# A change to a kernel

A Trainium2 kernel in raw Bass. Each change is traced through the code before it is run; then its result is given, and at the end why.

## The inputs

From the reference program:

~~~python
kernel_name = 'mk_macaron_d1_jaxref_r8_3c3bdf'
~~~

The reference program's inputs, by name, type and shape:

~~~text
L0_attn_x: float32 [1, 1024, 256]
L0_attn_Wq: float32 [256, 256]
L0_attn_bq: float32 [256]
L0_attn_Wk: float32 [256, 64]
L0_attn_bk: float32 [64]
L0_attn_Wv: float32 [256, 64]
L0_attn_bv: float32 [64]
L0_attn_Wo: float32 [256, 256]
L0_attn_bo: float32 [256]
L0_ffn_gate_w: float32 [16, 256]
L0_ffn_sgate_w: float32 [1, 256]
L0_ffn_w13: float32 [16, 352, 256]
L0_ffn_w2: float32 [16, 256, 176]
L0_ffn_shared_gate_up_w: float32 [1408, 256]
L0_ffn_shared_down_w: float32 [256, 704]
~~~

## The kernel

This version passes the check below. Parts that the changes do not touch are left out, as marked.

~~~python
import concourse.bass as bass
from concourse import mybir
from contextlib import ExitStack
F32, F16, BF16, I32 = mybir.dt.float32, mybir.dt.float16, mybir.dt.bfloat16, mybir.dt.int32
ALU, ACT, AX = mybir.AluOpType, mybir.ActivationFunctionType, mybir.AxisListType
P = 128
T, D = 1024, 256
TT = T // P
KC = D // P
NE, FE, FS = 16, 176, 704
TOPK = 4
FEXP = NE * FE
MX = FEXP // P
MT = -(-(FEXP + FS) // P)
# ... lines 15 to 21 stand in the diff
OFF_A, OFF_B = 2 * WGU, 2 * WGU + 2 * D
NST = 4
CAP = T + P
XR = D + NE + 2
NG_E = 4
# ... lines 27 to 31 left out
NP = TT // 2
NH, NKV, HD = 32, 8, 8
GQ = NH // NKV
QW, KW = NH * HD, NKV * HD
QKV = QW + 2 * KW
ROW = 32
# ... lines 38 to 40 left out
WS = 64.0
NEG = -1.0e30
SCALE = HD ** -0.5
RING = 3
ORDER = (0, 1, 3, 4, 7, 6, 5, 2)
# ... lines 46 to 51 left out
NROT = 4
LN_TILES = (TPC, 2)
LOW_POOL = (0, 1, 2, 3, 4, 5)
# ... lines 55 to 58 left out
    first, rest, out = min(t + 1, 4), max(t - 3, 0), []
# ... lines 60 to 65 left out
    PE, DVE, ACTE, POOL = range(4)
# ... lines 67 to 155 left out
    at = [[0] * 4 for _ in streams]
    def start(i, engine):
        e, j, cost, after, _ = queue[i][engine][at[i][engine]]
# ... lines 159 to 163 left out
        after = [a for a in after if a[1] >= 0]
# ... lines 165 to 180 left out
        _, i, engine, begin = min(ready)
        e, j, cost, _, final = queue[i][engine][at[i][engine]]
# ... lines 183 to 197 left out
    jobs = [("S", s) for s in range(NS)]
    for g, pairs in enumerate(((0, 2, 4), (6, 8, 10), (12, 14, 16), (18, 20))):
# ... lines 200 to 209 left out
def build(nc, x_in, w_in, gate_in, qkvo_in, bias_in, rope_in, ident_in, mask_in, out):
    ctx = ExitStack()
    with ctx:
        def sb(name, shape, dt):
            return ctx.enter_context(nc.sbuf_tensor(name, shape, dt))
        def sem(name):
            return ctx.enter_context(nc.semaphore(name))
# ... lines 217 to 223 stand in the diff
        W_ex = sb("W_ex", [P, NE, WE_N], F16)
        gate_f = sb("gate_f", [P, KC, NG], F32)
        gate_h = sb("gate_h", [P, 2, KC, NG], F16)
# ... lines 227 to 234 left out
        R2 = sb("R2", [P, 4096], F32)
        xn = R1[:, 0:2048].rearrange("p (t d) -> p t d", t=TT)
# ... lines 237 to 245 left out
        xgT = R2[:, 0:512].bitcast(F16).rearrange("p (s n) -> p s n", s=2)
        hTe = R2[:, 512:896].bitcast(F16).rearrange("p (s n) -> p s n", s=2)
        h_hl = R2[:, 896:1280].bitcast(F16).rearrange("p (s a n) -> p s a n", s=2, a=2)
        sg_e = R2[:, 1280:1632].rearrange("p (s n) -> p s n", s=2)
        h_e = R2[:, 1632:1984].rearrange("p (s n) -> p s n", s=2)
        y_sb = R2[:, 2048:3072].rearrange("p (s n) -> p s n", s=4)
# ... lines 252 to 262 stand in the diff
        kT = sb("kT", [P, NKV, T], F16)
        stage = kT[:, :, :].rearrange("p g n -> p (g n)").bitcast(F32).rearrange("p (s n) -> p s n", s=NST)
# ... lines 265 to 271 left out
        pad_f = pad_sb[:, :]
        rot_a = sb("rot_a", [P, NROT, QW + KW], F32)
        maskf = rot_a[:, 0, 0:2 * P].rearrange("p (a n) -> p a n", a=2)
        rot_b = sb("rot_b", [P, QW + KW], F32)
# ... lines 276 to 294 stand in the diff
        st = sb("st", [P, TT, 6], F32)
        mv = sb("mv", [P, TT, 2], F32)
# ... lines 297 to 306 left out
        rest = sb("rest", [P, TT, NE + TOPK], F32)
        coef = sb("coef", [P, 4], F32)
        coef_of = sb("coef_of", [P, NE], F32)
        ones = sb("ones", [P, P], F16)
# ... lines 311 to 317 stand in the diff
        s_w = [sem(f"s_w{i}") for i in range(NST)]
        s_dve = sem("s_dve")
        s_pool = sem("s_pool")
        s_iota = sem("s_iota")
        s_whi = sem("s_whi")
        s_wlo = sem("s_wlo")
# ... lines 324 to 339 left out
        s_slot = sem("s_slot")
        s_tab = sem("s_tab")
        s_pad_src = sem("s_pad_src")
        s_tab_p = sem("s_tab_p")
        s_zero = [sem(f"s_zero{f}") for f in range(2)]
        s_token = sem("s_token")
        s_coef = sem("s_coef")
        s_scat = [sem(f"s_scat{i}") for i in range(TOPK)]
        s_pad = sem("s_pad")
        s_gu = [sem(f"s_gu{c}") for c in range(NC)]
        s_sg = [sem(f"s_sg{c}") for c in range(NC)]
        s_v = [sem(f"s_v{c}") for c in range(NC)]
        s_hhi = [sem(f"s_hhi{c}") for c in range(NC)]
# ... lines 353 to 358 stand in the diff
        s_gue = sem("s_gue")
        s_sge = sem("s_sge")
# ... lines 361 to 365 left out
        s_ye = sem("s_ye")
        s_ysb = sem("s_ysb")
        s_add = [sem(f"s_add{i}") for i in range(2)]
# ... lines 369 to 388 left out
        jobs = staging_jobs()
# ... lines 390 to 397 left out
        x_bank, gu_bank, h_bank, y_bank = bank[2:4], bank[0:2], bank[4:6], bank[6:8]
# ... lines 399 to 413 left out
        def tile_rows(n, kind):
            s = n % NX
            rows, first = {F32: (row_f, early_f), F16: (row_h, early_h), I32: (row_i, early_i)}[kind]
            return first[:, s, :] if s < TOPK - 1 else rows[:, n % 8, :]
        def adds_up_to(n):
            return 16 * (n // 2 + 1)
        def loads_up_to(j):
            return j // NST + 1
        def job_parts(j, part):
            kind, i = jobs[j]
            src = stage[:, j % NST, :]
            if kind == "S":
                return [(W_sh[:, part, i, :], src[:, 0:WC])]
            if kind == "Q":
                return [(qkvo_h[:, part, i, :], src[:, 0:QKV + D])]
            if kind == "V":
                return [(bias_h[0:1, part, :], src[0:1, 0:QKV + D])]
            if kind == "P":
                out = []
                for half in range(2):
                    tile = src[:, half * 2 * D:(half + 1) * 2 * D].rearrange("p (u k n) -> p k u n", u=2, k=KC)
                    for e, f, c, n in expert_spans(i + half):
                        to = W_ex[:, e, part * WGU:(part + 1) * WGU].rearrange("p (k u f) -> p k u f", k=KC, u=2)
                        out += [(to[:, k, :, f:f + n], tile[:, k, :, c:c + n]) for k in range(KC)]
                return out
            off = OFF_A if kind == "A" else OFF_B
            at = [(0, P)] if kind == "A" else [(0, 64)] if part else [(0, 64), (64, FB)]
# ... lines 441 to 451 stand in the diff
            kind, i = jobs[j]
            to, done = stage[:, j % NST, :], s_w[j % NST]
            if kind == "S":
                eng.dma_start(to[:, 0:WC], w_in[MX + i]).then_inc(done, 16)
            elif kind == "Q":
                eng.dma_start(to[:, 0:QKV + D], qkvo_in[:, i, :]).then_inc(done, 16)
# ... lines 458 to 470 left out
        def _(sp):
            def load_tokens(f, s):
                n = f * NX + s
                if s == 0:
                    sp.wait_ge(s_tab, f + 1)
                    sp.wait_ge(s_pad, 16 * (NE * (f + 1) + 1))
                if s < TOPK:
                    sp.wait_ge(s_scat[TOPK - 1 - s], 16 * TT * (f + 1))
# ... lines 479 to 486 stand in the diff
                    sp.dma_start(xg_dram[NE * CAP:NE * CAP + P, :], pad_f).then_inc(s_pad, 16)
# ... lines 488 to 503 stand in the diff
                    for a in range(2):
                        rows = acc_dram[f][a][g * 2 * P:(g + 1) * 2 * P, :].rearrange("(t p) d -> p t d", p=P)
                        sp.dma_start(acc[:, a, 2 * g:2 * g + 2, :], rows).then_inc(s_acc[g], 16)
            xv = x_in.rearrange("(t p) d -> t p d", p=P)
            for t in range(TT):
                sp.dma_start(x_res[:, t, :], xv[t]).then_inc(s_x[t], 16)
# ... lines 510 to 516 left out
            sp.dma_start(maskf, mask_in).then_inc(s_late, 16)
            sp.dma_start(rope[:], rope_in).then_inc(s_late, 16)
            fill_pads(0)
            ov = out.rearrange("(t p) d -> p t d", p=P)
# ... lines 521 to 532 stand in the diff
                pair = slice(2 * g, 2 * g + 2)
                sp.wait_ge(s_comb, NP + g + 1)
                sp.dma_start(ov[:, pair, :], x_res[:, pair, :]).then_inc(s_out, 16)
            sp.wait_ge(s_out, 16 * NP)
        @block.gpsimd
        def _(pool):
            def constants():
                nc.gpsimd.iota(e_row[:], pattern=[[CAP, NE]], base=1, channel_multiplier=0,
# ... lines 541 to 565 stand in the diff
            def pad_rows():
                nc.gpsimd.memset(pad_f[:, 0:D + NE], 0.0)
                nc.gpsimd.iota(pad_f[:, D + NE:XR].bitcast(I32), pattern=[[0, XR - D - NE]], base=T,
                               channel_multiplier=1).then_inc(s_pad_src, 1)
# ... lines 570 to 580 left out
            def scatter(f):
# ... lines 582 to 585 left out
                for k in reversed(range(TOPK)):
                    for t in range(TT):
                        nc.gpsimd.indirect_dma_start(
                            xg_dram, bass.IndirectOffsetOnAxis(ap=slot[:, t, k:k + 1], axis=0),
                            row_f[:, t, :], None).then_inc(s_scat[k], 16)
            def add_up(f, s):
# ... lines 592 to 608 stand in the diff
            low_parts(1)
            for _, p in pool_events:
                pool.wait_ge(s_xh, 2 * TT + p + 1)
                nc.gpsimd.tensor_tensor(x_hl[:, ORDER[p], 1, :], xn[:, ORDER[p], :], x_hl[:, ORDER[p], 0, :],
                                        ALU.subtract).then_inc(s_xl[0], 1)
# ... lines 614 to 619 left out
        def _(act):
            def weights_high(j):
                act.wait_ge(s_w[j % NST], 16 * loads_up_to(j))
                parts = job_parts(j, 0)
                for to, src in parts:
# ... lines 625 to 631 stand in the diff
                    act.wait_ge(s_var, LN_BASE[r] + g + 1)
                    part = slice(g * LN_TILES[r], (g + 1) * LN_TILES[r])
                    nc.scalar.activation(sd[:, part], mv[:, part, 1], ACT.Sqrt).then_inc(s_sd, 1)
                def high_part(t):
                    act.wait_ge(s_xn, r * TT + t + 1)
                    nc.scalar.activation(x_hl[:, t, 0, :], xn[:, t, :], ACT.Copy).then_inc(s_xh, 1)
# ... lines 638 to 678 left out
            def silu_expert(n):
# ... lines 680 to 682 left out
                nc.scalar.activation(sg_e[:, n % 2, :], gu_bank[n % 2][:, 0:FE], ACT.Silu,
                                     scale=1.0 / WS).then_inc(s_sge, 1)
            def high_expert(n):
# ... lines 686 to 688 left out
                nc.scalar.activation(h_hl[:, n % 2, 0, 0:FE], h_e[:, n % 2, :], ACT.Copy).then_inc(s_hhie, 1)
# ... lines 690 to 696 stand in the diff
                        silu(f, s, c)
# ... lines 698 to 775 left out
        def _(dve):
            chain = [0]
            def link(ins):
                chain[0] += 1
                ins.then_inc(s_dve, 1)
                dve.wait_ge(s_dve, chain[0])
# ... lines 782 to 836 left out
            def router(f):
# ... lines 838 to 859 left out
                ins = nc.vector.tensor_scalar(sel[:, 0:TT, :], rest[:, :, 0:NE], 0.0, None, ALU.is_lt)
                ins.then_inc(s_sel, 1)
                dve.wait_ge(s_sel, f + 1)
# ... lines 863 to 873 stand in the diff
                ins.then_inc(s_rank_read, 1)
# ... lines 875 to 915 stand in the diff
                    ins = nc.vector.scalar_tensor_tensor(out=to, in0=src, scalar=WS, in1=hi, op0=ALU.mult,
                                                         op1=ALU.subtract)
                ins.then_inc(s_wlo, 1)
            def gated(f, s, c):
                n, rows = f * NS + s, FR if s == NS - 1 else P
# ... lines 921 to 943 left out
            def hidden_out(n):
                dve.wait_ge(s_hp, n + 1)
                if n >= 2:
                    dve.wait_ge(s_ye, n - 1)
                nc.vector.tensor_copy(hTe[:, n % 2, :], h_bank[n % 2][:, 0:192].bitcast(F16)).then_inc(s_hTe, 1)
            def low_expert(n):
                dve.wait_ge(s_hhie, n + 1)
                nc.vector.tensor_tensor(h_hl[:, n % 2, 1, 0:FE], h_e[:, n % 2, :], h_hl[:, n % 2, 0, 0:FE],
# ... lines 952 to 958 stand in the diff
            def result_out(n):
                dve.wait_ge(s_ye, n + 1)
                dve.wait_ge(s_coef, n + 1)
                if n >= 4:
# ... lines 963 to 968 stand in the diff
                link(nc.vector.tensor_tensor(x_res[:, pair, :], x_res[:, pair, :], acc[:, 0, pair, :], ALU.add))
                nc.vector.tensor_tensor(x_res[:, pair, :], x_res[:, pair, :], acc[:, 1, pair, :],
                                        ALU.add).then_inc(s_comb, 1)
            def ffn(f):
                router(f)
                for s in range(NS):
                    for c in range(NC):
                        gated(f, s, c)
                        if (s, c) == (0, 0):
# ... lines 978 to 984 stand in the diff
                    if s == 1:
# ... lines 986 to 993 left out
                for s in range(NX + 2):
# ... lines 995 to 1002 left out
                    if s >= 2:
# ... lines 1004 to 1009 stand in the diff
            nc.vector.scalar_tensor_tensor(out=gate_h[:, 1], in0=gate_f[:], scalar=WS, in1=gate_h[:, 0],
                                           op0=ALU.mult, op1=ALU.subtract).then_inc(s_glo, 1)
# ... lines 1012 to 1127 left out
        def _(pe):
            def split_product(o, stat, mov, k_parts, first=True, last=True, **kw):
                n = 0
                for k in range(k_parts):
                    for a, b in ((0, 0), (0, 1), (1, 0)):
                        ins = nc.tensor.matmul(o, stat(a, k), mov(b, k), start=first and n == 0,
                                               stop=last and n == 3 * k_parts - 1, **kw)
                        n += 1
                return ins
# ... lines 1137 to 1160 left out
            def down(f, s, c):
                rows = FR if s == NS - 1 else P
                pe.wait_ge(s_hlo[c], f * NS + s + 1)
                for t in range(c * TPC, (c + 1) * TPC):
                    o = bank[4 + t // 2][:, (t % 2) * D:(t % 2 + 1) * D]
                    ins = split_product(o, lambda a, k: hT[0:rows, a, s % 2, t * P:(t + 1) * P],
                                        lambda b, k: W_sh[0:rows, b, s, 2 * D:3 * D], 1,
# ... lines 1168 to 1174 stand in the diff
                for q in range(2 * KC):
# ... lines 1176 to 1193 stand in the diff
                if n >= 2:
                    pe.wait_ge(s_hTe, n - 1)
# ... lines 1196 to 1202 left out
            def expert_down(f, s, e):
                n = f * NX + s
# ... lines 1205 to 1220 stand in the diff
                                     lambda b, k: gate_h[:, b, k, :], KC)
            def ffn(f):
# ... lines 1223 to 1251 left out
                pe.wait_ge(s_tab, f + 1)
                expert = {}
                for s in range(-1, NX + 2):
                    n = f * NX + s
# ... lines 1256 to 1262 stand in the diff
                            pe.wait_ge(s_shared, (f + 1) * TT)
                        expert_down(f, s - 2, expert.pop(s - 2))
# ... lines 1265 to 1271 left out
            def project(t, to):
                pe.wait_ge(s_xT, TT + t + 1)
                for part in range(2):
                    nc.tensor.matmul(to[:, 0:QKV], ones[0:1, :], bias_h[0:1, part, 0:QKV], start=part == 0, stop=False)
# ... lines 1276 to 1282 stand in the diff
            for e in events[2:]:
                kind, t = e[0], e[1]
# ... lines 1285 to 1418 left out
        full = np.zeros((MT * P, D), f32)
# ... lines 1420 to 1438 left out
    after = np.triu(np.full((P, P), NEG, f32), 1)
# ... lines 1440 to 1448 left out
~~~

## The check

Each version is built for the chip and then run in the instruction-level simulator with its race detector on. The run must end, and the outputs must be finite and agree with the reference within bounds. A version can fail by a data race, a semaphore race, a deadlock, NaN or inf, wrong values, a read of memory that it has not written, or a refusal by the build. The simulator fills memory that was never written with NaN and refuses most reads of bytes that still belong to an earlier tile.

## Change 1, to the kernel above

~~~diff
--- before.py
+++ after.py
@@ -15,7 +15,10 @@
 FR = FEXP + FS - (MT - 1) * P
 assert 2 * FR == P
 NS = MT - MX
-NX = T * 4 // P + NE - 1
+HALF = P // 2
+NX = (T * 4 + NE * HALF) // P
+HALVES_AT = tuple(range(4, 4 + 2 * NE, 4))
+FAR = float(1 << 15)
 FB = FE - P
 WGU = 2 * KC * FE
 WE_N = 2 * WGU + 4 * D
@@ -217,7 +220,8 @@
         psum = ctx.enter_context(nc.psum_tensor("psum", [P, 8 * 512], F32))
         bank = [psum[:, 512 * i:512 * (i + 1)] for i in range(8)]
         xg_dram = nc.dram_tensor("xg_dram", (NE * CAP + P, XR), F32).ap()
-        acc_dram = [[nc.dram_tensor(f"acc_dram{f}{a}", (T + P, D), F32).ap() for a in range(2)] for f in range(2)]
+        acc_dram = [[nc.dram_tensor(f"acc_dram{f}{a}", ((2 - a) * (T + P), D), F32).ap() for a in range(2)]
+                    for f in range(2)]
         x_res = sb("x_res", [P, TT, D], F32)
         xT = sb("xT", [P, 2, KC, T], F16)
         W_sh = sb("W_sh", [P, 2, NS, WC], F16)
@@ -252,11 +256,21 @@
         rank = R2[:, 3072:3216]
         key = R2[:, 3216:3344].rearrange("p (t e) -> p t e", t=TT)
         key8 = R2[:, 3472:3536].rearrange("p (t k) -> p t k", t=TT)
+        far = R2[:, 3344:3472].rearrange("p (t e) -> p t e", t=TT)
+        far8 = R2[:, 3536:3568].rearrange("p (t k) -> p t k", t=TT)
         sel = R2[:, 3600:3672].bitcast(F16).rearrange("p (t e) -> p t e", t=TT + 1)
         over = R2[:, 3672:3800].rearrange("p (e j) -> p e j", j=TT)
         tiles_e = R2[:, 3800:3816]
         ends = R2[:, 3816:3832]
         starts = R2[:, 3832:3848]
+        full = R2[:, 3848:3864]
+        limit = R2[:, 3864:3880]
+        halves = R2[:, 3880:3896]
+        half_ends = R2[:, 3896:3912]
+        flag = R2[:, 3912:3920]
+        no_flag = R2[:, 3920:3928]
+        pairs = R2[:, 3928:3929]
+        number = R2[:, 3936:3936 + NX]
         qaug = R2[:, :].bitcast(F16).rearrange("p (t h r) -> p t h r", t=TT, r=ROW)
         acc = R2[:, :].rearrange("p (a t d) -> p a t d", a=2, t=TT)
         prob = R1[:, 0:4096].rearrange("p (s g n) -> p s g n", s=2, g=GLO)
@@ -276,19 +290,22 @@
         qTs = sb("qTs", [P, 2 * GHI * GQ * P + 4 * GQ * P], F16)
         qT1 = qTs[:, 0:2048].rearrange("p (s a n) -> p s a n", s=2, a=GHI * GQ)
         qT2 = qTs[:, 2048:4096].rearrange("p (s j n) -> p s j n", s=4, j=GQ)
-        past = qTs[:, 0:2 * (NX + 1) * NE].bitcast(F32).rearrange("p (i e) -> p i e", e=NE)
-        begun = qTs[:, 2 * (NX + 1) * NE:4 * (NX + 1) * NE].bitcast(F32).rearrange("p (i e) -> p i e", e=NE)
+        past = qTs[:, 0:2 * NX * NE].bitcast(F32).rearrange("p (i e) -> p i e", e=NE)
+        begun = qTs[:, 2 * NX * NE:4 * NX * NE].bitcast(F32).rearrange("p (i e) -> p i e", e=NE)
         zeros = rot_b[:, 0:D]
         m_part = sb("m_part", [P, NH, 2], F32)
         m_row = sb("m_row", [P, UH], F32)
         oT = sb("oT", [P, 2, 512], F32)
-        whose = oT[:, :, :].rearrange("p a n -> p (a n)")[:, 0:(NX + 1) * NE].rearrange("p (i e) -> p i e", e=NE)
-        tab_f = oT[0:1, 1, 256:496].rearrange("p (a n) -> p a n", a=5)
+        tables_f = oT[:, :, :].rearrange("p a n -> p (a n)")
+        whose = tables_f[:, 0:NX * NE].rearrange("p (i e) -> p i e", e=NE)
+        W_half = [qTs[:, 0:WE_N], rot_a[:, :, :].rearrange("p s n -> p (s n)").bitcast(F16)[:, 0:WE_N]]
+        whose_half = tables_f[:, NX * NE:(NX + 8) * NE].rearrange("p (i e) -> p i e", e=NE)
+        tab_f = tables_f[:, (NX + 8) * NE:(NX + 8) * NE + 5 * NX].rearrange("p (a n) -> p a n", a=5)
         o_rs = sb("o_rs", [P, 2, GQ, GLO], F32)
         o_tok = sb("o_tok", [P, D], F32)
         slot = o_tok[:, 0:32].bitcast(I32).rearrange("p (t k) -> p t k", t=TT)
-        tab_e = o_tok[0:1, 32:80].bitcast(I32)
-        tab_r = o_tok[0:1, 80:128].bitcast(I32)
+        tab_e = o_tok[:, 32:32 + NX].bitcast(I32)
+        tab_r = o_tok[:, 80:80 + NX].bitcast(I32)
         tab_p = o_tok[0:1, 128:144].bitcast(I32)
         o_hl = sb("o_hl", [P, 2, D], F16)
         oTT = sb("oTT", [P, 2, KC, P], F16)
@@ -311,7 +328,13 @@
         below = sb("below", [P, P], F16)
         e_row = sb("e_row", [P, NE], F32)
         step128 = sb("step128", [P, TT], F32)
-        index = sb("index", [P, NX + 1], F32)
+        step64 = sb("step64", [P, TT], F32)
+        index = sb("index", [P, NX], F32)
+        passed = sb("passed", [P, NX], F32)
+        half_turn = sb("half_turn", [P, NE // 2], F32)
+        half_row = sb("half_row", [P, 1], F32)
+        half_acc = sb("half_acc", [P, 1], I32)
+        half_token = sb("half_token", [P, 2, 1], I32)
         s_x = [sem(f"s_x{t}") for t in range(TT)]
         s_const = sem("s_const")
         s_late = sem("s_late")
@@ -353,6 +376,10 @@
         s_hlo = [sem(f"s_hlo{c}") for c in range(NC)]
         s_y = [sem(f"s_y{c}") for c in range(NC)]
         s_shared = sem("s_shared")
+        s_wlo_pool = sem("s_wlo_pool")
+        s_token_half = sem("s_token_half")
+        s_second_half = [sem(f"s_second_half{g}") for g in range(NP)]
+        s_w_half = sem("s_w_half")
         s_xg = [sem(f"s_xg{i}") for i in range(8)]
         s_xgp = sem("s_xgp")
         s_xgT = sem("s_xgT")
@@ -441,11 +468,19 @@
             return [(W_ex[r:r + rows, NG_E * i:NG_E * (i + 1), off + part * D:off + (part + 1) * D],
                      src[0:rows].rearrange("p (e n) -> p e n", e=NG_E)) for r, rows in at]
         def jobs_of_position(s, c):
-            counts = (1, 1, 1, 2, 2, 2, 2, 2, 2, 2, 2, 1)
+            counts = (1, 1, 1, 2, 2, 2, 2, 2, 2, 2, 3, 4)
             first = 1 + sum(counts[:2 * s + c])
             return range(first, first + counts[2 * s + c])
-        job_of_tile = {1: 21, 3: 22, 5: 23, 7: 24, 13: 25, 15: 26, 16: 27}
-        group_jobs = [max(j for j, job in enumerate(jobs) if job == ("B", g)) + 1 for g in range(NE // NG_E)]
+        job_of_tile = {1: 25, 3: 26, 5: 27}
+        pool_jobs = (21, 22, 23, 24)
+        expert_jobs = max(j for j, job in enumerate(jobs) if job[0] == "B") + 1
+        def rounded(eng, count):
+            on_pool = sum(j in pool_jobs for j in range(count))
+            eng.wait_ge(s_wlo, count - on_pool)
+            if on_pool:
+                eng.wait_ge(s_wlo_pool, on_pool)
+        def loads_of(n):
+            return sum(2 if m % NX in HALVES_AT else 1 for m in range(n % 8, n + 1, 8))
         block = ctx.enter_context(nc.Block())
         w_rows = w_in.rearrange("m p n -> (m p) n")[:, 2 * D:3 * D]
         def load_job(eng, j):
@@ -479,8 +514,12 @@
                 if n >= 8:
                     sp.wait_ge(s_xgp, n - 7)
                     sp.wait_ge(s_add[n % 2], adds_up_to(n - 8))
-                r = sp.value_load(tab_r[0:1, s:s + 1], min_val=0, max_val=NE * CAP)
-                sp.dma_start(tile_rows(n, F32), xg_dram[bass.ds(r, P), :]).then_inc(s_xg[n % 8], 16)
+                parts = 2 if s in HALVES_AT else 1
+                size = P // parts
+                for h in range(parts):
+                    r = sp.value_load(tab_r[HALF * h:HALF * h + 1, s:s + 1], min_val=0, max_val=NE * CAP + HALF * h)
+                    sp.dma_start(tile_rows(n, F32)[size * h:size * (h + 1), :],
+                                 xg_dram[bass.ds(r, size), :]).then_inc(s_xg[n % 8], 16)
             def fill_pads(f):
                 sp.wait_ge(s_pad_src, f + 1)
                 if f == 0:
@@ -488,16 +527,34 @@
                 sp.wait_ge(s_tab_p, f + 1)
                 for e in range(NE):
                     r = sp.value_load(tab_p[0:1, e:e + 1], min_val=0, max_val=NE * CAP - P)
-                    sp.dma_start(xg_dram[bass.ds(r, P), :], pad_f).then_inc(s_pad, 16)
-            def clear_first(a):
-                sp.dma_start(acc_dram[0][a].rearrange("(t p) d -> p t d", p=P),
+                    sp.dma_start(xg_dram[bass.ds(r, HALF), :], pad_f[0:HALF]).then_inc(s_pad, 16)
+            ACCS = ((0, 0), (1, 0), (0, T + P))
+            def clear_first(i):
+                a, row = ACCS[i]
+                sp.dma_start(acc_dram[0][a][row:row + T + P, :].rearrange("(t p) d -> p t d", p=P),
                              zeros.unsqueeze(1).to_broadcast([P, TT + 1, D])).then_inc(s_zero[0], 16)
             def clear_second(i):
-                a, half = i // 2, slice(i % 2 * P, (i % 2 + 1) * P)
+                (a, row), half = ACCS[i // 2], slice(i % 2 * P, (i % 2 + 1) * P)
                 sp.wait_ge(s_m, 2 * i + 1)
-                sp.dma_start(acc_dram[1][a][:, half].rearrange("(t p) d -> p t d", p=P),
+                sp.dma_start(acc_dram[1][a][row:row + T + P, half].rearrange("(t p) d -> p t d", p=P),
                              zeros2.unsqueeze(1).to_broadcast([P, TT + 1, P])).then_inc(s_zero[1], 16)
+            def load_weights_of_half(f, s):
+                j = f * len(HALVES_AT) + HALVES_AT.index(s)
+                if j >= 2:
+                    before = j - 2
+                    sp.wait_ge(s_ye, before // len(HALVES_AT) * NX + HALVES_AT[before % len(HALVES_AT)] + 1)
+                e = sp.value_load(tab_e[HALF:HALF + 1, s:s + 1], min_val=0, max_val=NE - 1)
+                for parts, at, end in ((P, 0, OFF_B), (64 + FB, OFF_B, OFF_B + D), (64, OFF_B + D, WE_N)):
+                    sp.dma_start(W_half[j % 2][0:parts, at:end], W_ex[0:parts, bass.ds(e, 1), at:end]
+                                 .rearrange("p o n -> p (o n)")).then_inc(s_w_half, 16)
+            def load_second_halves(f):
+                sp.wait_ge(s_add[0], adds_up_to(f * NX + HALVES_AT[-1]))
+                for g in range(NP):
+                    rows = acc_dram[f][0][T + P + g * 2 * P:T + P + (g + 1) * 2 * P, :]
+                    sp.dma_start(xn[:, 2 * g:2 * g + 2, :],
+                                 rows.rearrange("(t p) d -> p t d", p=P)).then_inc(s_second_half[g], 16)
             def load_sums(f):
+                load_second_halves(f)
                 for n in (f * NX + NX - 2, f * NX + NX - 1):
                     sp.wait_ge(s_add[n % 2], adds_up_to(n))
                 for g in range(NP):
@@ -521,12 +578,14 @@
             for f in range(2):
                 if f:
                     sp.wait_ge(s_zero_src, 1)
-                    for i in range(4):
+                    for i in range(6):
                         clear_second(i)
                     fill_pads(f)
                 for s in range(NX):
                     load_tokens(f, s)
-                    if f == 0 and s in (3, 4):
+                    if s - 2 in HALVES_AT:
+                        load_weights_of_half(f, s - 2)
+                    if f == 0 and 3 <= s < 6:
                         clear_first(s - 3)
                 load_sums(f)
             for g in range(NP):
@@ -541,25 +600,37 @@
                                allow_small_or_imprecise_dtypes=True)
                 nc.gpsimd.iota(step128[:], pattern=[[P, TT]], base=0, channel_multiplier=0,
                                allow_small_or_imprecise_dtypes=True)
-                nc.gpsimd.iota(index[:], pattern=[[1, NX + 1]], base=0, channel_multiplier=0,
+                nc.gpsimd.iota(step64[:], pattern=[[P, TT]], base=HALF, channel_multiplier=0,
                                allow_small_or_imprecise_dtypes=True)
+                nc.gpsimd.iota(index[:], pattern=[[1, NX]], base=0, channel_multiplier=0,
+                               allow_small_or_imprecise_dtypes=True)
+                first = HALVES_AT[0] + 1
+                nc.gpsimd.memset(passed[:, 0:first], 0.0)
+                nc.gpsimd.iota(passed[:, first:first + 2 * NE], pattern=[[1, NE // 2], [0, 4]], base=1,
+                               channel_multiplier=0, allow_small_or_imprecise_dtypes=True)
+                nc.gpsimd.memset(passed[:, first + 2 * NE:NX], NE / 2)
+                nc.gpsimd.iota(half_turn[:], pattern=[[2, NE // 2]], base=1, channel_multiplier=0,
+                               allow_small_or_imprecise_dtypes=True)
+                nc.gpsimd.memset(half_row[:], float(HALF))
                 nc.gpsimd.memset(ones[:], 1.0)
                 nc.gpsimd.memset(zeros, 0.0).then_inc(s_pool, 1)
                 pool.wait_ge(s_pool, 1)
+                nc.gpsimd.affine_select(out=half_row[:], in_=half_row[:], pattern=[[0, 1]], compare_op=ALU.is_ge,
+                                        fill=0.0, base=-HALF, channel_multiplier=1)
                 nc.gpsimd.affine_select(out=below[:], in_=ones[:], pattern=[[1, P]], compare_op=ALU.is_gt, fill=0.0,
                                         base=0, channel_multiplier=-1).then_inc(s_iota, 1)
             def attention_tiles(s):
-                if s == 18:
-                    pool.wait_ge(s_wlo, len(jobs))
+                if s == 12:
+                    rounded(pool, len(jobs))
                     nc.gpsimd.memset(kT[:, 0:NKV // 2, :].rearrange("p g n -> p (g n)").bitcast(F32), 0.0)
-                elif s == 24:
+                elif s == 18:
                     nc.gpsimd.memset(kT[:, NKV // 2:NKV, :].rearrange("p g n -> p (g n)").bitcast(F32), 0.0)
-                elif s == 28:
+                elif s == 23:
                     nc.gpsimd.memset(kaug[:], 0.0)
                     nc.gpsimd.memset(vals[:], 0.0).then_inc(s_pool, 1)
-                elif s == 30:
+                elif s == 25:
                     nc.gpsimd.memset(zeros2, 0.0).then_inc(s_zero_src, 1)
-                elif s == 32:
+                elif s == 28:
                     pool.wait_ge(s_pool, 2)
                     nc.gpsimd.memset(kaug[:, :, :, 24:26], 1.0)
                     nc.gpsimd.memset(vals[:, :, :, HD:HD + 1], 1.0).then_inc(s_ready, 1)
@@ -592,17 +663,32 @@
                 n = f * NX + s
                 pool.wait_ge(s_ysb, n + 1)
                 if s == 0:
-                    pool.wait_ge(s_zero[f], 64 if f else 32)
+                    pool.wait_ge(s_zero[f], 96 if f else 32)
+                if s == HALVES_AT[0] and f == 0:
+                    pool.wait_ge(s_zero[f], 48)
+                to = tile_rows(n, I32)[:, D + NE:D + NE + 1]
+                if s in HALVES_AT:
+                    j = f * len(HALVES_AT) + HALVES_AT.index(s)
+                    nc.gpsimd.tensor_tensor(half_token[:, j % 2], to, half_acc[:], ALU.add).then_inc(s_token_half, 1)
+                    pool.wait_ge(s_token_half, j + 1)
+                    to = half_token[:, j % 2]
                 if n >= 2:
                     pool.wait_ge(s_add[n % 2], adds_up_to(n - 2))
-                nc.gpsimd.indirect_dma_start(
-                    acc_dram[f][n % 2], bass.IndirectOffsetOnAxis(ap=tile_rows(n, I32)[:, D + NE:D + NE + 1], axis=0),
-                    y_sb[:, n % 4, :], None, compute_op=ALU.add).then_inc(s_add[n % 2], 16)
+                nc.gpsimd.indirect_dma_start(acc_dram[f][n % 2], bass.IndirectOffsetOnAxis(ap=to, axis=0),
+                                             y_sb[:, n % 4, :], None, compute_op=ALU.add).then_inc(s_add[n % 2], 16)
+            def weights_low_pool(j):
+                pool.wait_ge(s_whi, j + 1)
+                for (to, src), (hi, _) in zip(job_parts(j, 1), job_parts(j, 0)):
+                    ins = nc.gpsimd.scalar_tensor_tensor(out=to, in0=src, scalar=WS, in1=hi, op0=ALU.mult,
+                                                         op1=ALU.subtract)
+                ins.then_inc(s_wlo_pool, 1)
             constants()
             token_numbers()
             pad_rows()
             low_parts(0)
             scatter(0)
+            for j in pool_jobs:
+                weights_low_pool(j)
             for s in range(NX):
                 add_up(0, s)
                 attention_tiles(s)
@@ -625,7 +711,7 @@
                     ins = nc.scalar.activation(to, src, ACT.Copy, scale=WS)
                 ins.then_inc(s_whi, 1)
                 if j >= 1 and j + NST - 1 < len(jobs):
-                    act.wait_ge(s_wlo, j)
+                    rounded(act, j)
                     load_job(act, j + NST - 1)
             def layer_norm(r):
                 def deviation(g):
@@ -690,7 +776,7 @@
             def ffn(f):
                 act.wait_ge(s_d, f + 1)
                 if f:
-                    act.wait_ge(s_zero[1], 64)
+                    act.wait_ge(s_zero[1], 96)
                 nc.scalar.activation(ex[:], lg[:], ACT.Exp).then_inc(s_ex, 1)
                 for s in range(NS):
                     for c in range(NC):
@@ -863,11 +949,6 @@
                 nc.vector.scalar_tensor_tensor(out=cf, in0=sel[:, 0:TT, :], scalar=0.5 / WS, in1=pr[:, :, 0:NE],
                                                op0=ALU.mult, op1=ALU.mult)
                 link(nc.vector.tensor_scalar(rden[:, :, 1], rden[:, :, 1], 0.5 / WS, None, ALU.mult))
-            def chosen(keys, offset):
-                at = rank[:, 0:TT * NE].rearrange("p (t e) -> p t e", t=TT)
-                link(nc.vector.tensor_tensor(keys, at, offset.unsqueeze(1).to_broadcast([P, TT, NE]), ALU.add))
-                link(nc.vector.scalar_tensor_tensor(out=keys, in0=rest[:, :, 0:NE], scalar=0.0, in1=keys,
-                                                    op0=ALU.is_lt, op1=ALU.mult))
             def slots(f):
                 dve.wait_ge(s_rank, f + 1)
                 ins = nc.vector.tensor_copy(rank, bank[7][:, 0:(TT + 1) * NE])
@@ -875,41 +956,91 @@
                 dve.wait_ge(s_rank_read, f + 1)
                 if f == 0:
                     dve.wait_ge(s_iota, 1)
-                chosen(key, e_row[:])
+                    nc.vector.tensor_scalar(half_acc[:], half_row[:], (T + P) / HALF, None, ALU.mult)
+                    nc.vector.scalar_tensor_tensor(out=half_turn[:], in0=half_row[:].to_broadcast([P, NE // 2]),
+                                                   scalar=1.0 / HALF, in1=half_turn[:], op0=ALU.mult, op1=ALU.add)
+                at = rank[:, 0:TT * NE].rearrange("p (t e) -> p t e", t=TT)
+                count = rank[:, TT * NE:(TT + 1) * NE].unsqueeze(2).to_broadcast([P, NE, TT])
+                nc.vector.tensor_tensor(key, at, e_row[:].unsqueeze(1).to_broadcast([P, TT, NE]), ALU.add)
+                link(nc.vector.tensor_tensor(over, count, step64[:].unsqueeze(1).to_broadcast([P, NE, TT]), ALU.is_gt))
+                link(nc.vector.tensor_reduce(full, over, axis=AX.X, op=ALU.add))
+                link(nc.vector.tensor_scalar(limit, full, float(P), None, ALU.mult))
+                link(nc.vector.tensor_tensor(far, at, limit.unsqueeze(1).to_broadcast([P, TT, NE]), ALU.is_ge))
+                link(nc.vector.scalar_tensor_tensor(out=key, in0=far, scalar=FAR, in1=key, op0=ALU.mult, op1=ALU.add))
+                link(nc.vector.scalar_tensor_tensor(out=key, in0=rest[:, :, 0:NE], scalar=0.0, in1=key,
+                                                    op0=ALU.is_lt, op1=ALU.mult))
                 for t in range(TT):
                     ins = nc.vector.max(key8[:, t, :], key[:, t, :])
                 link(ins)
-                nc.vector.tensor_scalar(slot[:], key8[:, :, 0:TOPK], -1.0, None, ALU.add).then_inc(s_slot, 1)
+                link(nc.vector.tensor_scalar(far8, key8[:, :, 0:TOPK], FAR, -FAR, ALU.is_gt, ALU.mult))
+                nc.vector.scalar_tensor_tensor(out=slot[:], in0=key8[:, :, 0:TOPK], scalar=-1.0, in1=far8,
+                                               op0=ALU.add, op1=ALU.add).then_inc(s_slot, 1)
             def tables(f, piece):
-                count, nx = rank[:, TT * NE:(TT + 1) * NE], NX + 1
-                numbers = index[:].unsqueeze(2).to_broadcast([P, nx, NE])
+                count = rank[:, TT * NE:(TT + 1) * NE]
+                numbers = number.unsqueeze(2).to_broadcast([P, NX, NE])
+                at_halves = slice(HALVES_AT[0], HALVES_AT[-1] + 1, 4)
+                turns = half_turn[:].unsqueeze(2).to_broadcast([P, NE // 2, NE])
                 if piece == 1:
-                    link(nc.vector.tensor_scalar(tab_f[:, 3, 0:NE], e_row[0:1], -1.0, None, ALU.add))
-                    nc.vector.tensor_tensor(tab_p, tab_f[:, 3, 0:NE], count[0:1], ALU.add).then_inc(s_tab_p, 1)
+                    link(nc.vector.tensor_scalar(tab_f[0:1, 3, 0:NE], e_row[0:1], -1.0, None, ALU.add))
+                    nc.vector.tensor_tensor(tab_p, tab_f[0:1, 3, 0:NE], count[0:1], ALU.add).then_inc(s_tab_p, 1)
                     link(nc.vector.tensor_tensor(over, count.unsqueeze(2).to_broadcast([P, NE, TT]),
                                                  step128[:].unsqueeze(1).to_broadcast([P, NE, TT]), ALU.is_gt))
                     link(nc.vector.tensor_reduce(tiles_e, over, axis=AX.X, op=ALU.add))
-                    link(nc.vector.tensor_scalar(tiles_e, tiles_e, 1.0, None, ALU.max))
-                    link(nc.vector.tensor_tensor_scan(ends, ones[:, 0:NE], tiles_e, 0.0, ALU.mult, ALU.add))
-                    link(nc.vector.tensor_tensor(starts, ends, tiles_e, ALU.subtract))
+                    link(nc.vector.tensor_tensor(halves, tiles_e, full, ALU.subtract))
+                    nc.vector.tensor_tensor_scan(ends, ones[:, 0:NE], full, 0.0, ALU.mult, ALU.add)
+                    link(nc.vector.tensor_tensor_scan(half_ends, ones[:, 0:NE], halves, 0.0, ALU.mult, ALU.add))
+                    nc.vector.tensor_tensor(starts, ends, full, ALU.subtract)
+                    link(nc.vector.tensor_scalar(flag, step128[:], 2.0 / P, half_ends[:, NE - 1:NE], ALU.mult,
+                                                 ALU.is_lt))
+                    nc.vector.tensor_scalar(no_flag, flag, -1.0, 1.0, ALU.mult, ALU.add)
+                    link(nc.vector.tensor_reduce(pairs, flag, axis=AX.X, op=ALU.add))
+                    link(nc.vector.tensor_scalar(number, passed[:], pairs, None, ALU.min))
+                    link(nc.vector.tensor_tensor(number, index[:], number, ALU.subtract))
                 elif piece == 2:
-                    nc.vector.tensor_tensor(past, numbers, ends.unsqueeze(1).to_broadcast([P, nx, NE]), ALU.is_ge)
-                    link(nc.vector.tensor_tensor(begun, numbers, starts.unsqueeze(1).to_broadcast([P, nx, NE]),
+                    nc.vector.tensor_tensor(past, numbers, ends.unsqueeze(1).to_broadcast([P, NX, NE]), ALU.is_ge)
+                    link(nc.vector.tensor_tensor(begun, numbers, starts.unsqueeze(1).to_broadcast([P, NX, NE]),
                                                  ALU.is_ge))
+                    nc.vector.tensor_tensor(whose_half, half_ends.unsqueeze(1).to_broadcast([P, NE // 2, NE]), turns,
+                                            ALU.is_equal)
+                    link(nc.vector.tensor_tensor(whose, begun, past, ALU.subtract))
+                    link(nc.vector.tensor_tensor(whose_half, whose_half,
+                                                 halves.unsqueeze(1).to_broadcast([P, NE // 2, NE]), ALU.mult))
                 elif piece == 3:
-                    link(nc.vector.tensor_tensor(whose, begun, past, ALU.subtract))
-                    nc.vector.tensor_reduce(tab_f[:, 4, 0:nx], past[0:1], axis=AX.X, op=ALU.add)
-                    link(nc.vector.tensor_tensor(begun[0:1], past[0:1],
-                                                 tiles_e[0:1].unsqueeze(1).to_broadcast([1, nx, NE]), ALU.mult))
+                    nc.vector.tensor_reduce(tab_f[:, 4, :], past, axis=AX.X, op=ALU.add)
+                    link(nc.vector.tensor_tensor(begun, past, full.unsqueeze(1).to_broadcast([P, NX, NE]), ALU.mult))
+                    nc.vector.tensor_reduce(tab_f[:, 1, :], begun, axis=AX.X, op=ALU.add)
+                    link(nc.vector.tensor_tensor(whose[:, at_halves, :], whose[:, at_halves, :],
+                                                 no_flag.unsqueeze(2).to_broadcast([P, NE // 2, NE]), ALU.mult))
+                    nc.vector.tensor_tensor(whose[:, at_halves, :], whose[:, at_halves, :], whose_half, ALU.add)
+                    link(nc.vector.tensor_tensor(past[:, 0:NE // 2, :], whose_half,
+                                                 index[:, 0:NE].unsqueeze(1).to_broadcast([P, NE // 2, NE]), ALU.mult))
+                    nc.vector.tensor_reduce(tab_f[:, 3, 0:NE // 2], past[:, 0:NE // 2, :], axis=AX.X, op=ALU.add)
+                    link(nc.vector.scalar_tensor_tensor(out=limit, in0=e_row[:], scalar=-1.0, in1=limit, op0=ALU.add,
+                                                        op1=ALU.add))
+                    link(nc.vector.tensor_tensor(begun[:, 0:NE // 2, :], whose_half,
+                                                 limit.unsqueeze(1).to_broadcast([P, NE // 2, NE]), ALU.mult))
+                    link(nc.vector.tensor_reduce(tab_f[:, 0, 0:NE // 2], begun[:, 0:NE // 2, :], axis=AX.X,
+                                                 op=ALU.add))
                 else:
-                    nc.vector.tensor_reduce(tab_f[:, 1, 0:nx], begun[0:1], axis=AX.X, op=ALU.add)
-                    nc.vector.tensor_scalar(tab_e, tab_f[:, 4, 0:nx], NE - 1.0, None, ALU.min)
-                    link(nc.vector.tensor_scalar(tab_f[:, 2, 0:nx], index[0:1], ends[0:1, NE - 1:NE], float(P),
-                                                 ALU.is_lt, ALU.mult))
-                    link(nc.vector.tensor_tensor(tab_f[:, 1, 0:nx], index[0:1], tab_f[:, 1, 0:nx], ALU.subtract))
-                    link(nc.vector.tensor_tensor(tab_f[:, 1, 0:nx], tab_f[:, 1, 0:nx], tab_f[:, 2, 0:nx], ALU.mult))
-                    nc.vector.scalar_tensor_tensor(out=tab_r, in0=tab_f[:, 4, 0:nx], scalar=float(CAP),
-                                                   in1=tab_f[:, 1, 0:nx], op0=ALU.mult, op1=ALU.add).then_inc(s_tab, 1)
+                    expert, row = tab_f[:, 4, :], tab_f[:, 1, :]
+                    half_e, half_r, spare = tab_f[:, 3, 0:NE // 2], tab_f[:, 0, 0:NE // 2], tab_f[:, 0, NE // 2:NE]
+                    nc.vector.tensor_scalar(spare, half_turn[:], half_ends[:, NE - 1:NE], float(NE * CAP), ALU.is_gt,
+                                            ALU.mult)
+                    nc.vector.tensor_scalar(tab_f[:, 2, :], number, ends[:, NE - 1:NE], float(P), ALU.is_lt, ALU.mult)
+                    link(nc.vector.tensor_tensor(row, number, row, ALU.subtract))
+                    nc.vector.tensor_tensor(spare, spare, flag, ALU.mult)
+                    link(nc.vector.tensor_tensor(row, row, tab_f[:, 2, :], ALU.mult))
+                    nc.vector.tensor_tensor(half_r, half_r, spare, ALU.add)
+                    link(nc.vector.scalar_tensor_tensor(out=row, in0=expert, scalar=float(CAP), in1=row, op0=ALU.mult,
+                                                        op1=ALU.add))
+                    nc.vector.tensor_scalar(row, row, half_row[:], None, ALU.add)
+                    link(nc.vector.tensor_scalar(expert, expert, NE - 1.0, None, ALU.min))
+                    nc.vector.tensor_tensor(expert[:, at_halves], expert[:, at_halves], no_flag, ALU.mult)
+                    link(nc.vector.tensor_tensor(row[:, at_halves], row[:, at_halves], no_flag, ALU.mult))
+                    nc.vector.tensor_tensor(expert[:, at_halves], expert[:, at_halves], half_e, ALU.add)
+                    link(nc.vector.tensor_tensor(row[:, at_halves], row[:, at_halves], half_r, ALU.add))
+                    nc.vector.tensor_copy(tab_e, expert)
+                    nc.vector.tensor_copy(tab_r, row).then_inc(s_tab, 1)
             def weights_low(j):
                 dve.wait_ge(s_whi, j + 1)
                 for (to, src), (hi, _) in zip(job_parts(j, 1), job_parts(j, 0)):
@@ -952,7 +1083,7 @@
                                         ALU.subtract).then_inc(s_hloe, 1)
             def coefficient(f, s):
                 n = f * NX + s
-                dve.wait_ge(s_xg[n % 8], 16 * (n // 8 + 1))
+                dve.wait_ge(s_xg[n % 8], 16 * loads_of(n))
                 nc.vector.scalar_tensor_tensor(out=coef_of[:], in0=tile_rows(n, F32)[:, D:D + NE], scalar=1.0,
                                                in1=whose[:, s, :], op0=ALU.mult, op1=ALU.mult,
                                                accum_out=coef[:, n % 4:n % 4 + 1]).then_inc(s_coef, 1)
@@ -963,6 +1094,10 @@
                     dve.wait_ge(s_add[n % 2], adds_up_to(n - 4))
                 nc.vector.tensor_scalar(y_sb[:, n % 4, :], y_bank[n % 2][:, 0:D], coef[:, n % 4:n % 4 + 1], None,
                                         ALU.mult).then_inc(s_ysb, 1)
+            def second_half(f, g):
+                pair = slice(2 * g, 2 * g + 2)
+                dve.wait_ge(s_second_half[g], 16 * (f + 1))
+                link(nc.vector.tensor_tensor(x_res[:, pair, :], x_res[:, pair, :], xn[:, pair, :], ALU.add))
             def combine(f, g):
                 pair = slice(2 * g, 2 * g + 2)
                 dve.wait_ge(s_acc[g], 32 * (f + 1))
@@ -978,7 +1113,8 @@
                             slots(f)
                         if f == 0:
                             for j in jobs_of_position(s, c):
-                                weights_low(j)
+                                if j not in pool_jobs:
+                                    weights_low(j)
                         low(f, s, c)
                     if 1 <= s <= 4:
                         tables(f, s)
@@ -1004,6 +1140,8 @@
                         result_out(n - 2)
                     if f == 0 and s in job_of_tile:
                         weights_low(job_of_tile[s])
+                for g in range(NP):
+                    second_half(f, g)
             nc.vector.memset(pr[:, :, NE:NE + TOPK], -1.0)
             layer_norm(0)
             dve.wait_ge(s_ghi, 1)
@@ -1168,7 +1306,7 @@
                                         first=s == 0 and t % 2 == 0, last=s == NS - 1, skip_group_check=True)
                 ins.then_inc(s_y[c], 1)
             def tokens(n):
-                pe.wait_ge(s_xg[n % 8], 16 * (n // 8 + 1))
+                pe.wait_ge(s_xg[n % 8], 16 * loads_of(n))
                 if n >= 2:
                     pe.wait_ge(s_xgT, n - 1)
                 ps = x_bank[n % 2][:, 0:256].bitcast(F16)
@@ -1176,18 +1314,31 @@
                     ins = nc.tensor.transpose(ps[:, q * P:(q + 1) * P], tile_rows(n, F16)[:, q * P:(q + 1) * P],
                                               ident16[:])
                 ins.then_inc(s_xgp, 1)
+            def weights_of_tile(f, s):
+                e = pe.value_load(tab_e[0:1, s:s + 1], min_val=0, max_val=NE - 1)
+                def first(parts, at, size):
+                    return W_ex[0:parts, bass.ds(e, 1), at:at + size].rearrange("p o n -> p (o n)")
+                if s not in HALVES_AT:
+                    return [first]
+                j = f * len(HALVES_AT) + HALVES_AT.index(s)
+                pe.wait_ge(s_w_half, 48 * (j + 1))
+                return [first, lambda parts, at, size: W_half[j % 2][0:parts, at:at + size]]
             def expert_gate_up(f, s, e):
                 n = f * NX + s
-                if f == 0 and s < NE and s % NG_E == 0:
-                    pe.wait_ge(s_wlo, group_jobs[s // NG_E])
+                if f == 0 and s == 0:
+                    rounded(pe, expert_jobs)
                 pe.wait_ge(s_xgT, n + 1)
                 if n >= 2:
                     pe.wait_ge(s_he, n - 1)
-                ins = split_product(
-                    gu_bank[n % 2][:, 0:2 * FE],
-                    lambda a, k: xgT[:, n % 2, (a * KC + k) * P:(a * KC + k + 1) * P],
-                    lambda b, k: W_ex[:, bass.ds(e, 1), b * WGU + k * 2 * FE:b * WGU + (k + 1) * 2 * FE]
-                    .rearrange("p o n -> p (o n)"), KC)
+                size, m = P // len(e), 0
+                for k in range(KC):
+                    for a, b in ((0, 0), (0, 1), (1, 0)):
+                        for h, own in enumerate(e):
+                            at = (a * KC + k) * P + size * h
+                            ins = nc.tensor.matmul(
+                                gu_bank[n % 2][size * h:size * (h + 1), 0:2 * FE], xgT[:, n % 2, at:at + size],
+                                own(P, b * WGU + k * 2 * FE, 2 * FE), start=m == 0, stop=m == 3 * KC - 1)
+                        m += 1
                 ins.then_inc(s_gue, 1)
             def hidden(n):
                 pe.wait_ge(s_hloe, n + 1)
@@ -1205,16 +1356,15 @@
                 pe.wait_ge(s_hTe, n + 1)
                 if n >= 2:
                     pe.wait_ge(s_ysb, n - 1)
-                def rows(part, off, parts=P):
-                    at = off + part * D
-                    return W_ex[0:parts, bass.ds(e, 1), at:at + D].rearrange("p o n -> p (o n)")
-                o, h = y_bank[n % 2][:, 0:D], hTe[:, n % 2, :]
-                nc.tensor.matmul(o, h[:, 0:P], rows(0, OFF_A), start=True, stop=False)
-                nc.tensor.matmul(o, h[:, 0:P], rows(1, OFF_A), start=False, stop=False)
-                nc.tensor.matmul(o, h[:, P:2 * P], rows(0, OFF_A), start=False, stop=False)
-                nc.tensor.matmul(o, h[0:64 + FB, 2 * P:3 * P], rows(0, OFF_B, 64 + FB), start=False, stop=False)
-                nc.tensor.matmul(o, h[0:FB, 2 * P:3 * P], rows(1, OFF_B, FB), start=False,
-                                 stop=True).then_inc(s_ye, 1)
+                size = P // len(e)
+                steps = ((0, P, 0, OFF_A), (0, P, D, OFF_A), (P, P, 0, OFF_A), (2 * P, 64 + FB, 0, OFF_B),
+                         (2 * P, FB, D, OFF_B))
+                for m, (at, parts, to, off) in enumerate(steps):
+                    for h, own in enumerate(e):
+                        ins = nc.tensor.matmul(y_bank[n % 2][size * h:size * (h + 1), 0:D],
+                                               hTe[0:parts, n % 2, at + size * h:at + size * (h + 1)],
+                                               own(parts, off + to, D), start=m == 0, stop=m == len(steps) - 1)
+                ins.then_inc(s_ye, 1)
             def logits(t):
                 return split_product(bank[6][:, t * NG:(t + 1) * NG],
                                      lambda a, k: xT[:, a, k, t * P:(t + 1) * P],
@@ -1256,7 +1406,7 @@
                     if s + 1 < NX:
                         tokens(n + 1)
                     if 0 <= s < NX:
-                        expert[s] = pe.value_load(tab_e[0:1, s:s + 1], min_val=0, max_val=NE - 1)
+                        expert[s] = weights_of_tile(f, s)
                         expert_gate_up(f, s, expert[s])
                     if s >= 2:
                         if s == 2:
@@ -1276,7 +1426,7 @@
                 return split_product(to[:, 0:QKV], lambda a, k: xT[:, a, k, t * P:(t + 1) * P],
                                      lambda b, k: qkvo_h[:, b, k, 0:QKV], KC, first=False)
             layer_norm(1, range(TPC))
-            pe.wait_ge(s_wlo, len(jobs))
+            rounded(pe, len(jobs))
             for t in range(2):
                 project(t, ring_bank[t]).then_inc(s_fill[t], 1)
             layer_norm(1, range(TPC, TT))
~~~

### Trace

1. The diff, hunk by hunk.
- Constants: `NX` 47 to 40, `HALVES_AT` = 4, 8, ..., 32, `FAR` = 32768.
- DRAM: `acc_dram[f][0]` grows to 2304 rows.
- R2 views: `far`, `far8`, `full`, `limit`, `halves`, `half_ends`, `flag`, `no_flag`, `pairs`, `number`.
- qTs, oT, rot_a and o_tok views: `past`, `begun`, `whose`, `whose_half`, `tab_f`, `W_half`, `tab_e`, `tab_r`.
- New SBUF: `step64`, `passed`, `half_turn`, `half_row`, `half_acc`, `half_token`.
- New semaphores: `s_wlo_pool`, `s_token_half`, `s_second_half`, `s_w_half`.
- Weight jobs: 21-24 go to GPSIMD, with `rounded` and `loads_of` for the waits.
- SP: split token loads, 64-row pads, three clears (f=0) or six (f=1), half weights, second-half sums into `xn`.
- Pool: new constants, moved memsets, shifted tokens, changed `s_zero` waits.
- ACT: `rounded` waits, and 96 on `s_zero[1]`.
- DVE: slots, tables, second-half adds.
- PE: 64-row matmul halves with their own weights.

2. Views. `NX` = (4096+1024)/128 = 40. `tab_f` starts at 48*16 = 768 and ends at 968, inside the 1024 columns of oT. `number` is 3936:3976 and `far8` 3536:3568; neither overlaps a printed live R2 view. `tab_e` is 32:72, `tab_r` 80:120, `tab_p` from 128. `WE_N` is 1408+1024 = 2432; qTs has at least 4096 F16 columns, and rot_a has 4*320 F32 = 2560 F16. These fit.

3. Can full tiles plus pairs exceed 40? Each expert's rounding adds at most 63 rows, so the total is below 5120, at most 79 halves. Rounding an odd number of halves up gives 40 tiles. A full tile with remainder 65 needs 63 pad rows and `pad_f[0:HALF]` supplies 64; a half with remainder 1 needs 63. The row count closes.

4. Keys and early loads. An ordinary key is at most about 18304 and a far key at least 32769, so `ALU.is_gt` with `FAR` separates them, exactly in fp32. Could tile 0 now belong to expert 1 before its scatter is awaited? If expert 0 has no full tile, its keys are all far, so the expert 1 key is the smallest and sits at k=3, which s=0 awaits. Tile 4 comes after the s=3 wait on `s_scat[0]`. Closed.

5. Tables. `passed` is 0 for 0..4, 1 for 5..8, and 8 from 33 on. With pairs=3, tile 20 has `passed` 4, min 3, number 17: right for an unflagged slot. `half_turn` is 1, 3, ... below partition 64 and 2, 4, ... above. A missing last half gets 0 + `NE * CAP` on the upper partitions only, so rows 18432..18495 are read, inside 18560. An unused tile reads `NE*CAP` and `NE*CAP+64`; the latter ends exactly at 18560. Dependent DVE operations have a `link` between them: the unlinked `row` addition of `half_row` is followed by `link(... expert ...)` before `row` is read again.

6. GPSIMD constants. `half_row` becomes 64 where p-64 >= 0, after the `s_pool` wait. DVE reads it after `s_iota`. `half_acc` is 64*18 = 1152, shifting upper tokens to at most 1151+1152 = 2303 < 2304. This keeps indices unique when both halves hold one token, which the Trainium skill's DMA page requires of an accumulating scatter.

7. Token loads. Tile 4 raises `s_xg[4]` by 32. `loads_of(12)` = 2+2 = 4, so the wait is 64. SP issues tile 12 only after `s_xgp` >= 5 and the add of tile 4, which follows both readers. Tile 36 gives slot 4 one further load. Closed.

8. `s_w_half`: can j=1 satisfy the wait for j=0? j=1 is issued after `load_tokens(0, 10)`, which awaits the add of tile 2. `expert_down` of tile 2 comes at PE step 4, after `pe.wait_ge(s_w_half, 48 * (j + 1))` for j=0. The next load is therefore ordered behind the previous wait. Buffer reuse awaits `s_ye` of j-2. `maskf` lies in rot_a under `W_half[1]`; its reader is in left-out lines and is not judged.

9. PE halves. Outputs start at partitions 0 and 64 and cover different quadrants, so one half's `start` clears no bits of the other. Contraction rows start at 0 on both operands. Five steps per half end with `stop` at m=4. Closed.

10. Weight jobs. The counts sum to 24, giving positions 1..24; DVE skips 21..24, Pool does them after `scatter(0)`, and tiles 1, 3, 5 take 25..27. `rounded(eng, 28)` waits for 24 on DVE and 4 on Pool. `expert_jobs` depends on the left-out job order, so the PE wait at tile 0 cannot be fully closed.

11. Second halves. SP awaits `s_add[0]` at 16*17 for tile 32; tile 34 is issued only after that value, so the wait is unambiguous. Later adds use rows below 1152 while SP reads from 1152. `xn` was consumed before the scatter, and `s_second_half[g]` orders the DVE read.

12. Clears for f=0. SP runs `if f == 0 and 3 <= s < 6: clear_first(s - 3)`. All three issue `.then_inc(s_zero[0], 16)`. Their final total is 48. Pool waits `pool.wait_ge(s_zero[f], 96 if f else 32)` at s=0 and 48 only at s=4. Which increments make 32? The intent is clears 0 and 1.

13. Is clear 2 held behind that wait? It is issued after `load_tokens(0, 5)`. There n=5, so the `n >= 8` waits are skipped and the `s < TOPK` wait too. SP reaches it without anything from `add_up(0, 0)`. Pool's `s_ysb` >= 1 needs no token load beyond tile 3. The third clear can therefore be in flight together with the first two before the wait passes.

14. Does one queue order the completions? The Trainium skill's DMA page says completion is not FIFO per issuing engine, and that sharing one semaphore among DMAs in flight lets later engine completions fill the count. Clear 0 = 16, clear 1 = 0, clear 2 = 16 meets 32 while `acc_dram[0][1]` is uncleared; partial counts do the same for `acc_dram[0][0]`. Before the change only two clears existed and 32 was their total. At f=1 the wait of 96 is the full total of six, so that one closes.

15. Weighing. Fault: the wait for 32 on `s_zero[0]` can be met by different increments, because clear 2 is unordered with it. This holds by program structure, even if timing leaves the values right. A data race on the accumulators would follow from the same hole, but the ambiguous wait is met first. The other new counts use full totals or an ordered next load. The forecast is a semaphore race; the main doubt is whether the detector takes increments from one issuing queue as ordered.

Verdict before the run: it fails with a semaphore race (chance of passing: 24 in 100).

### Result

The version was refused by the build.

~~~text
ValueError: I-2698: Engine Pool is invalid for TensorScalarPtr instruction. Must be DVE. A scalar_tensor_tensor runs only on the Vector engine (DVE), and the compiler refuses the program. Use nc.vector.scalar_tensor_tensor
  line 1597, in program_and_arrays: build(nc, *aps, out)
  line 596, in build: @block.gpsimd
  line 691, in _: weights_low_pool(j)
  line 682, in weights_low_pool: ins = nc.gpsimd.scalar_tensor_tensor(out=to, in0=src, scalar=WS, in1=hi, op0=ALU.mult,
~~~

## Trying a fix

The build says `scalar_tensor_tensor` runs only on DVE and names `weights_low_pool`. Change 1 moved jobs 21 to 24 to GPSIMD there and kept the fused form. The same arithmetic needs two permitted Pool instructions: `src` times 64, then minus `hi`, with a wait between. Scaling `src` in place is possible: `s_whi` shows that ACT has read it, and the slot reload waits for `s_wlo_pool`. Column 0 of `step64` is 64 everywhere, equal to `WS`. Moving the jobs back to DVE would undo the split. The other printed Pool calls do not use this form. Steps 12 to 14 already found a second fault: 32 on `s_zero[0]` can be met with clear 2 counted. Waiting for all three clears, 48, cures it.

~~~diff
--- before.py
+++ after.py
@@ -378,4 +378,5 @@
         s_shared = sem("s_shared")
         s_wlo_pool = sem("s_wlo_pool")
+        s_w_scaled = sem("s_w_scaled")
         s_token_half = sem("s_token_half")
         s_second_half = [sem(f"s_second_half{g}") for g in range(NP)]
@@ -664,7 +665,5 @@
                 pool.wait_ge(s_ysb, n + 1)
                 if s == 0:
-                    pool.wait_ge(s_zero[f], 96 if f else 32)
-                if s == HALVES_AT[0] and f == 0:
-                    pool.wait_ge(s_zero[f], 48)
+                    pool.wait_ge(s_zero[f], 96 if f else 48)
                 to = tile_rows(n, I32)[:, D + NE:D + NE + 1]
                 if s in HALVES_AT:
@@ -679,7 +678,13 @@
             def weights_low_pool(j):
                 pool.wait_ge(s_whi, j + 1)
+                for _, src in job_parts(j, 1):
+                    factor = step64[0:src.shape[0], 0:1]
+                    for _ in src.shape[2:]:
+                        factor = factor.unsqueeze(2)
+                    ins = nc.gpsimd.tensor_tensor(src, src, factor.to_broadcast(list(src.shape)), ALU.mult)
+                ins.then_inc(s_w_scaled, 1)
+                pool.wait_ge(s_w_scaled, pool_jobs.index(j) + 1)
                 for (to, src), (hi, _) in zip(job_parts(j, 1), job_parts(j, 0)):
-                    ins = nc.gpsimd.scalar_tensor_tensor(out=to, in0=src, scalar=WS, in1=hi, op0=ALU.mult,
-                                                         op1=ALU.subtract)
+                    ins = nc.gpsimd.tensor_tensor(to, src, hi, ALU.subtract)
                 ins.then_inc(s_wlo_pool, 1)
             constants()
~~~

Pool already subtracts an F16 tensor from an F32 one in `low_parts`, and multiplying by 64 is exact, so the low weights keep their values. The new semaphore orders the two passes. Clear 2 is issued without waiting for any add, so 48 at tile 0 cannot deadlock. New risks are the broadcast shape and any overlap between the parts of one job, which would scale twice. Hidden faults are a larger doubt: `W_half[1]` over `maskf`, and left-out users of the reused views. Chance of passing: 54 in 100.

The patched version passed the check.

The run confirms that the two `nc.gpsimd.tensor_tensor` passes build and keep the values; the patched version was not run on a chip. The patch cures the refusal for the check and leaves the four jobs on Pool. It gives up adds that begin before the third clear has landed. The change from 32 to 48 was not run alone. The forecast places a subtraction in `low_parts`, whose body is left out; the printed one stands under `for _, p in pool_events:`.

## Why change 1 failed

The rule that decides the case comes from the build's message: whether an instruction form is legal depends on the engine that issues it, and this is settled before any data value, schedule or count matters. Before the change the fused form was issued in `weights_low` on `nc.vector`, where it is accepted, and the printed Pool subtraction used `tensor_tensor`.

On a chip. The build refuses this version, so no program exists and nothing reaches a chip.

The trace in hindsight. Step 10 left out a test. It recounted the jobs and took for granted that Pool can run what it is handed. It never quoted `ins = nc.gpsimd.scalar_tensor_tensor(`, and step 1 recorded only that jobs 21-24 go to GPSIMD. The code printed before the change uses `nc.gpsimd.tensor_tensor` for Pool subtraction and keeps every printed `scalar_tensor_tensor` on `nc.vector`. That contrast marked an untried pairing of instruction and engine to settle before any semaphore was counted.

Steps 12 to 14 named a second hole, the wait for 32 while a third clear can also raise `s_zero[0]`. The build stopped first, and the patched version waits for 48, so no run shows what the check would have said of 32. An increment is safe there only if it is ordered after the wait or after the increments that the wait counted, and no printed line orders clear 2 after either. Step 14's split of 16, 0 and 16 goes too far, though. Each clear spans 128 partitions and so uses all 16 DMA engines, and by the Trainium skill's DMA page an engine's increment lands only after that engine's earlier writes, so all 16 increments of clear 2 cannot land with none of clear 1. The hole is in mixed counts: three increments from some engines can make up for missing ones from others. Step 15 ranked this hole first, although a build refusal precedes any run. Step 8's count of 48 and step 9's five matmul steps had no part in the refusal.

To carry over. When a change moves work from DVE to Pool, check each moved instruction form for legality on Pool before its waits; a `scalar_tensor_tensor` is accepted on DVE only.
